# A change to a kernel

A Trainium2 kernel in Tile. Each change is traced through the code before it is run; then its result is given, and at the end why.

## The inputs

The reference program's inputs, by name, type and shape:

~~~text
L0_attn_a_x: float32 [8, 512, 256]
L0_attn_a_Wq: float32 [256, 256]
L0_attn_a_bq: float32 [256]
L0_attn_a_Wk: float32 [256, 256]
L0_attn_a_bk: float32 [256]
L0_attn_a_Wv: float32 [256, 256]
L0_attn_a_bv: float32 [256]
L0_attn_a_Wo: float32 [256, 256]
L0_attn_a_bo: float32 [256]
L0_attn_b_scale1: float32 [256]
L0_attn_b_scale2: float32 [256]
L0_attn_b_wq: float32 [256, 256]
L0_attn_b_wk: float32 [256, 256]
L0_attn_b_wv: float32 [256, 256]
L0_attn_b_wg1: float32 [16, 256]
L0_attn_b_bg1: float32 [16]
L0_attn_b_wg2: float32 [256, 16]
L0_attn_b_bg2: float32 [256]
L0_attn_b_wog: float32 [256, 256]
L0_attn_b_bog: float32 [256]
L0_attn_b_wo: float32 [256, 256]
L0_attn_b_w_gate: float32 [1024, 256]
L0_attn_b_w_up: float32 [1024, 256]
L0_attn_b_w_down: float32 [256, 1024]
L0_ffn_router_w: float32 [16, 256]
L0_ffn_router_b: float32 [16]
L0_ffn_w1: float32 [1024, 256]
L0_ffn_b1: float32 [1024]
L0_ffn_w2: float32 [256, 1024]
L0_ffn_b2: float32 [256]
~~~

## The kernel

This version passes the check below. Parts that the changes do not touch are left out, as marked.

~~~python
import functools
import itertools
from contextlib import ExitStack
import concourse.bass as bass
import concourse.tile as tile
from concourse import mybir
from concourse.masks import make_block_diagonal, make_identity
from concourse._compat import with_exitstack
F32 = mybir.dt.float32
BF16 = mybir.dt.bfloat16
AF = mybir.ActivationFunctionType
ALU = mybir.AluOpType
AX = mybir.AxisListType
PSUM = bass.MemoryType.PSUM
P = 128
NB = 8
L = 512
D = 256
H = 16
DH = 16
NC2 = D // P
NG = 4
U = int(0.6 * L)
DFF = 1024
NF = DFF // P
NBLK = 16
TOPK = NBLK // 4
GATE_TEMP = 16.0
LN_EPS = 1e-5
RMS_EPS = 1e-6
REPL = -(2.0**127)
SENT = -(2.0**126)
MASKED = -1e38
@with_exitstack
def block_kernel(ctx: ExitStack, tc: tile.TileContext, t: dict, out: bass.AP):
    nc = tc.nc
    keep = ctx.enter_context(tc.tile_pool(name="keep", bufs=1))
    xres = keep.tile([P, NB, 4, D], F32, name="xres")
    x_in = t["L0_attn_a_x"].rearrange("b (k p) d -> p b k d", p=P)
    out_v = out.rearrange("b (k p) d -> p b k d", p=P)
    nc.sync.dma_start(out=xres[:, 0], in_=x_in[:, 0])
    ident = keep.tile([P, P], F32, name="ident")
    make_identity(nc, ident)
    eps = keep.tile([P, 1], F32, name="eps")
    nc.gpsimd.memset(eps, LN_EPS)
    def stats(pool, srcs, n, tag):
        st = pool.tile([P, n, 6], F32, tag=tag + "_st", name=tag + "_st")
        mv = pool.tile([P, n, 2], F32, tag=tag + "_mv", name=tag + "_mv")
        rs = pool.tile([P, n], F32, tag=tag + "_rs", name=tag + "_rs")
        for i, src in enumerate(srcs):
            nc.vector.bn_stats(st[:, i, :], src)
            nc.vector.bn_aggr(mv[:, i, :], st[:, i, :])
        nc.scalar.activation(rs, mv[:, :, 1], AF.Sqrt, bias=eps)
        nc.vector.reciprocal(rs, rs)
        return mv, rs
    def normalize(dst, src, mv, rs, i):
        nc.vector.tensor_scalar(
            dst, src, mv[:, i, 0:1], rs[:, i : i + 1], ALU.subtract, ALU.mult
        )
    def load_chunked(pool, name, src, eng):
        n = src.shape[0] // P
        w = pool.tile([P, n, src.shape[1]], F32, tag=name, name=name)
        eng.dma_start(out=w, in_=src.rearrange("(c p) m -> p c m", p=P))
        return w
    def load(pool, name, src, eng):
        w = pool.tile(list(src.shape), F32, tag=name, name=name)
        eng.dma_start(out=w, in_=src)
        return w
    def load_rows(pool, name, src, eng):
        n = src.shape[0]
        w = pool.tile([P, n], F32, tag=name, name=name)
        eng.dma_start(out=w, in_=src.partition_broadcast(P))
        return w
    share = ctx.enter_context(tc.tile_pool(name="share", bufs=1))
    with ExitStack() as outer:
        a_out = outer.enter_context(tc.tile_pool(name="a_out", bufs=1))
        ps_e = outer.enter_context(tc.tile_pool(name="a_e", bufs=3, space=PSUM))
        ps_m = outer.enter_context(tc.tile_pool(name="a_m", bufs=3, space=PSUM))
        ps_f = outer.enter_context(tc.tile_pool(name="a_f", bufs=1, space=PSUM))
        ps_acc = outer.enter_context(tc.tile_pool(name="a_acc", bufs=1, space=PSUM))
        def bank(name):
            return ps_e.tile([P, 512], F32, tag="e", name=name)
        def bank_m(name):
            return ps_m.tile([P, 512], F32, tag="m", name=name)
        def bank_f(name):
            return ps_f.tile([P, 512], F32, tag="f", name=name)
        def acc(name):
            return ps_acc.tile([P, 512], F32, tag="acc", name=name)
        outC = [
            share.tile([P, NC2, L], F32, tag="wide", name=f"outC{b}", bufs=8)
            for b in range(NB)
        ]
        den = a_out.tile([P, L], F32, name="den")
        neg = a_out.tile([P, L], F32, name="neg")
        mx = a_out.tile([P, 4, NB * H], F32, name="mx")
        work = a_out.tile([P, L + 8], F32, name="work")
        m8 = a_out.tile([P, 8], F32, name="m8")
        with ExitStack() as inner:
            a1 = inner.enter_context(tc.tile_pool(name="a1", bufs=1))
            a2 = inner.enter_context(tc.tile_pool(name="a2", bufs=2))
            def load_heads(name, src, eng):
                wp = load_chunked(a1, name + "_pad", src, eng)
                w = a1.tile([P, NC2, D], F32, name=name)
                nc.gpsimd.tensor_copy(
                    w.rearrange("p c (h d) -> p (c h) d", d=DH),
                    wp.rearrange("p c (h q) -> p (c h) q", q=32)[:, :, 0:DH],
                )
                return w
            def load_head_column(name, src, eng):
                w = a1.tile([P, NC2], F32, name=name)
                for h in range(H):
                    r = 16 * (h % 8)
                    eng.dma_start(
                        out=w[r : r + DH, h // 8 : h // 8 + 1],
                        in_=src[32 * (h % 4) : 32 * (h % 4) + DH, h // 4 : h // 4 + 1],
                    )
                return w
            wq = load_heads("wq", t["a_Wq_pad"], nc.scalar)
            wk = load_heads("wk", t["a_Wk_pad"], nc.scalar)
            wv = load_chunked(a1, "wv", t["L0_attn_a_Wv"], nc.scalar)
            bq = load_head_column("bq", t["a_bq_pad"], nc.sync)
            bk = load_head_column("bk", t["a_bk_pad"], nc.sync)
            bv = load_rows(a1, "bv", t["L0_attn_a_bv"], nc.scalar)
            bo = load_rows(a1, "bo", t["L0_attn_a_bo"], nc.scalar)
            for b in range(1, NB):
                nc.sync.dma_start(out=xres[:, b], in_=x_in[:, b])
            head_of = a1.tile([P, 4], F32, name="head_of")
            nc.gpsimd.memset(head_of, 1.0)
            nc.gpsimd.affine_select(
                out=head_of, in_=head_of, compare_op=ALU.is_ge, fill=0.0,
                base=0, pattern=[[-32, 4]], channel_multiplier=1,
            )
            nc.gpsimd.affine_select(
                out=head_of, in_=head_of, compare_op=ALU.is_ge, fill=0.0,
                base=DH - 1, pattern=[[32, 4]], channel_multiplier=-1,
            )
            own = a1.tile([P, 2], F32, name="own")
            one = a1.tile([P, 2], F32, name="one")
            kept = a1.tile([P, 2], F32, name="kept")
            nc.vector.tensor_reduce(own[:, 0:1], head_of, AX.X, ALU.add)
            nc.vector.tensor_scalar(own[:, 1:2], own[:, 0:1], -1.0, 1.0, ALU.mult, ALU.add)
            for e in range(2):
                nc.vector.tensor_reduce(
                    one[:, e : e + 1], ident[:, DH * (1 - e) :: 32], AX.X, ALU.add
                )
            nc.vector.tensor_scalar(kept, one, -1.0, 1.0, ALU.mult, ALU.add)
            vas = []
            for i in range(3):
                va = a1.tile([P, 4 * H // 2, 2, 32], F32, tag=f"va{i}", name=f"va{i}")
                nc.gpsimd.memset(va, 0.0)
                nc.gpsimd.memset(va[:, :, 0, DH : DH + 1], 1.0)
                nc.gpsimd.memset(va[:, :, 1, 0:1], 1.0)
                vas.append(va)
            ln = {}
            for b in range(2):
                mv, rs = stats(a1, [xres[:, b, k, :] for k in range(4)], 4, f"ln{b}")
                for k in range(4):
                    ln[b, k] = (mv[:, k, 0:1], rs[:, k : k + 1])
            def later_stats():
                n = 4 * (NB - 2)
                sm = a1.tile([P, n], F32, name="ln_sm")
                mean = a1.tile([P, n], F32, name="ln_mean")
                rs = a1.tile([P, n], F32, name="ln_rs")
                tiles = [(b, k) for b in range(2, NB) for k in range(4)]
                for i, (b, k) in enumerate(tiles):
                    junk = a2.tile([P, D], F32, tag="junk", name="junk")
                    nc.scalar.activation(
                        junk, xres[:, b, k, :], AF.Identity, accum_out=sm[:, i : i + 1]
                    )
                    if i % 4 == 3:
                        yield
                nc.gpsimd.tensor_scalar(sm, sm, -1.0 / D, None, ALU.mult)
                nc.gpsimd.tensor_scalar(mean, sm, -1.0, None, ALU.mult)
                for i, (b, k) in enumerate(tiles):
                    junk = a2.tile([P, D], F32, tag="junk", name="junk")
                    nc.scalar.activation(
                        junk, xres[:, b, k, :], AF.Square, bias=sm[:, i : i + 1],
                        accum_out=rs[:, i : i + 1],
                    )
                    if i % 4 == 3:
                        yield
                nc.scalar.activation(rs, rs, AF.Sqrt, bias=eps, scale=1.0 / D)
                nc.vector.reciprocal(rs, rs)
                for i, (b, k) in enumerate(tiles):
                    ln[b, k] = (mean[:, i : i + 1], rs[:, i : i + 1])
            fronts = {}
            def front(b, pick):
                xn = a2.tile([P, 4, D], F32, tag="xn", name=f"xn{b}", bufs=1)
                for k in range(4):
                    mean, rs = ln[b, k]
                    nc.vector.tensor_scalar(
                        xn[:, k, :], xres[:, b, k, :], mean, rs, ALU.subtract, ALU.mult
                    )
                nc.gpsimd.tensor_tensor(
                    xres[:, b], xres[:, b],
                    bo.unsqueeze(1).to_broadcast([P, 4, D]), ALU.add,
                )
                xnT = a2.tile([P, NC2, L], F32, tag="xnT", name=f"xnT{b}")
                xsum = a2.tile([P, NC2], F32, tag="xsum", name=f"xsum{b}")
                for c in range(NC2):
                    ps = pick(f"xnT_ps{b}")
                    for k in range(4):
                        nc.tensor.transpose(
                            ps[:, bass.ts(k, P)], xn[:, k, bass.ts(c, P)], ident
                        )
                    nc.scalar.activation(
                        xnT[:, c, :], ps, AF.Identity, accum_out=xsum[:, c : c + 1]
                    )
                    yield
                qs = [
                    a2.tile([P, NC2, L], F32, tag=f"q{e}", name=f"q{e}_{b}", bufs=3)
                    for e in range(2)
                ]
                ks = [
                    a2.tile([P, NC2, L], F32, tag=f"k{e}", name=f"k{e}_{b}", bufs=3)
                    for e in range(2)
                ]
                va = vas[b % 3]
                fronts[b] = (qs, ks, va)
                kb = a2.tile([P, 2, NC2], F32, tag="kb", name=f"kb{b}")
                def project(ps, w, m, c):
                    nc.tensor.matmul(
                        ps, w[:, c, bass.ts(m, P)], xnT[:, c, :],
                        start=(c == 0), stop=(c == NC2 - 1),
                    )
                for m in range(NC2):
                    ps = pick(f"q_ps{b}")
                    for c in range(NC2):
                        project(ps, wq, m, c)
                        if c == 0:
                            yield
                    for e in range(2):
                        nc.vector.tensor_scalar(
                            qs[e][:, m, :], ps, bq[:, m : m + 1], own[:, e : e + 1],
                            ALU.add, ALU.mult,
                        )
                    yield
                    if m == 0:
                        pm = pick(f"km_ps{b}")
                        for mm in range(NC2):
                            for c in range(NC2):
                                nc.tensor.matmul(
                                    pm[:, mm : mm + 1], wk[:, c, bass.ts(mm, P)],
                                    xsum[:, c : c + 1],
                                    start=(c == 0), stop=(c == NC2 - 1),
                                )
                        km = a2.tile([P, NC2], F32, tag="km", name=f"km{b}")
                        nc.vector.scalar_tensor_tensor(
                            km, pm[:, 0:NC2], 1.0 / L, bk, ALU.mult, ALU.add
                        )
                        nc.vector.tensor_tensor(km, bk, km, ALU.subtract)
                        for e in range(2):
                            nc.vector.tensor_scalar(
                                kb[:, e, :], km, kept[:, e : e + 1], one[:, e : e + 1],
                                ALU.mult, ALU.add,
                            )
                        yield
                    ps = pick(f"k_ps{b}")
                    for c in range(NC2):
                        project(ps, wk, m, c)
                        if c == 0:
                            yield
                    for e in range(2):
                        nc.scalar.activation(
                            ks[e][:, m, :], ps, AF.Identity,
                            bias=kb[:, e, m : m + 1], scale=kept[:, e : e + 1],
                        )
                    yield
                for kp in range(2):
                    ps = pick(f"v_ps{b}")
                    for i in range(2):
                        for c in range(NC2):
                            nc.tensor.matmul(
                                ps[:, bass.ts(i, D)],
                                xnT[:, c, bass.ts(2 * kp + i, P)],
                                wv[:, c, :],
                                start=(c == 0), stop=(c == NC2 - 1),
# ... lines 278 to 280 left out
                    for e in range(2):
                        nc.vector.tensor_tensor(
                            va[:, 16 * kp : 16 * kp + 16, e, DH * e : DH * e + DH].rearrange(
                                "p (k x) d -> p k x d", k=2
                            ),
                            ps.rearrange("p (k x e d) -> p k x e d", k=2, e=2, d=DH)[:, :, :, e, :],
                            bv.rearrange("p (x e d) -> p x e d", e=2, d=DH)[:, :, e, :]
                            .unsqueeze(1).to_broadcast([P, 2, H // 2, DH]),
                            ALU.add,
                        )
                    yield
            def place_maxima(b, qs, ks, va):
                pt = bank_f(f"mxT_ps{b}")
                for k in range(4):
                    nc.tensor.transpose(
                        pt[0:H, bass.ts(k, P)], mx[:, k, b * H : (b + 1) * H], ident
                    )
                negT = a2.tile([H, L], F32, tag="negT", name=f"negT{b}")
                nc.scalar.mul(negT, pt[0:H, :], -1.0)
                for e in range(2):
                    for m in range(NC2):
                        nc.sync.dma_start(
                            out=qs[e][DH * (1 - e) :: 32, m, :],
                            in_=negT[8 * e + 4 * m : 8 * e + 4 * m + 4, :],
                        )
                nc.sync.dma_start(out=neg[b * H : (b + 1) * H, :], in_=negT)
            def max_one(b, m, e, k, j, pick):
                qs, ks, _ = fronts[b]
                rows = bass.ts(j, 32)
                r = b * H + 8 * e + 4 * m + j
                s = pick(f"s1_{b}")
                nc.tensor.matmul(
                    s, qs[e][rows, m, bass.ts(k, P)], ks[e][rows, m, :], start=True, stop=True
                )
                nc.vector.tensor_reduce(mx[:, k, r : r + 1], s, AX.X, ALU.max)
            def exp_one(b, m, e, kt, j, pick):
                qs, ks, _ = fronts[b]
                rows = bass.ts(j, 32)
                s = pick(f"s2_{b}")
                nc.tensor.matmul(
                    s, ks[e][rows, m, bass.ts(kt, P)], qs[e][rows, m, :], start=True, stop=True
                )
                ex = a2.tile([P, L], F32, tag="e", name=f"e{b}", bufs=10)
                nc.scalar.activation(ex, s, AF.Exp, scale=1.0 / DH**0.5)
                return ex
            def weigh(av, m, e, kt, es, va):
                for j in range(4):
                    nc.tensor.matmul(
                        av[32 * j : 32 * j + 32, :],
                        va[:, 8 * kt + 4 * m + j, e, :],
                        es[j],
                        start=(kt == 0), stop=(kt == 3),
                    )
            def take(b, m, e, av):
                st = a2.tile([P, L], F32, tag=f"st{e}", name=f"st{e}_{b}")
                nc.scalar.copy(st, av)
                r = b * H + 8 * e + 4 * m
                nc.scalar.dma_start(out=den[r : r + 4, :], in_=st[DH * (1 - e) :: 32, :])
                o = own[:, e : e + 1]
                if e == 0:
                    nc.gpsimd.tensor_scalar(outC[b][:, m, :], st, o, o, ALU.mult, ALU.mult)
                else:
                    nc.gpsimd.tensor_scalar(st, st, o, o, ALU.mult, ALU.mult)
                    nc.gpsimd.tensor_tensor(
                        outC[b][:, m, :], outC[b][:, m, :], st, ALU.add
                    )
            def top_queries():
                nc.vector.memset(work[:, L : L + 8], SENT)
                nc.vector.tensor_copy(work[:, 0:L], neg[:, ::-1])
                left = L - U
                while left > 0:
                    nc.vector.max(out=m8, in_=work[:, 0:L])
                    if left < 8:
                        nc.vector.memset(m8[:, left:8], SENT)
                    nc.vector.match_replace(
                        out=work, in_to_replace=m8, in_values=work, imm_value=REPL
                    )
                    left -= 8
            steps = [
                (b, g // 2, g % 2, k) for b in range(NB) for g in range(4) for k in range(4)
            ]
            LAG = 18
            picks = itertools.cycle((bank, bank_m))
            first = front(0, lambda name: next(picks)(name))
            for _ in range(7):
                next(first)
            pieces = itertools.chain(first, front(1, bank_f))
            others = later_stats()
            av = None
            behind = None
            for n in range(len(steps) + LAG + 1):
                ahead = steps[n] if n < len(steps) else None
                here = steps[n - LAG] if 0 <= n - LAG < len(steps) else None
                if n >= 16 and ahead is not None and ahead[1:] == (0, 0, 0):
                    pieces = front(ahead[0] + 1, bank_f) if ahead[0] + 1 < NB else iter(())
                es = [None] * 4
                for half in range(2):
                    for i in range(4):
                        if here is not None and (i % 2 == half or ahead is None):
                            if ahead is not None or i // 2 == half:
                                pick = bank if ahead is not None or i % 2 == 0 else bank_m
                                es[i] = exp_one(*here, i, pick)
                        if ahead is not None and (i % 2 != half or here is None):
                            if here is not None or i // 2 == half:
                                pick = bank_m if here is not None or i % 2 else bank
                                max_one(*ahead, i, pick)
                    if half == 0 and behind is not None:
                        (b, m, e, kt), done = behind
                        if kt == 0:
                            av = acc(f"av{b}")
                        weigh(av, m, e, kt, done, fronts[b][2])
                        if kt == 3:
                            take(b, m, e, av)
                behind = (here, es) if here is not None else None
                next(pieces, None)
                if n < 16:
                    next(pieces, None)
                    next(others, None)
                if ahead is not None and ahead[1:] == (1, 1, 3):
                    place_maxima(ahead[0], *fronts[ahead[0]])
                    if ahead[0] == NB - 1:
                        top_queries()
        wpool = ctx.enter_context(tc.tile_pool(name="wpool", bufs=1, side="right"))
        wo_a = wpool.tile([P, NC2, D], F32, name="wo_a")
        for h in range(H):
            r = 16 * (h % 8)
            nc.scalar.dma_start(
                out=wo_a[r : r + DH, h // 8, :], in_=t["a_Wo_pad"][32 * h : 32 * h + DH, :]
            )
        rw = wpool.tile([P, NC2, 32], F32, name="rw")
        nc.gpsimd.memset(rw, 0.0)
        nc.sync.dma_start(
            out=rw[:, :, 0:NBLK], in_=t["f_router_wT"].rearrange("(c p) e -> p c e", p=P)
        )
        rb = load_rows(wpool, "rb", t["L0_ffn_router_b"], nc.sync)
        w1 = load_chunked(wpool, "w1", t["f_w1T"], nc.sync)
        b1 = load(wpool, "b1", t["f_b1c"], nc.sync)
        w2 = load_chunked(wpool, "w2", t["f_w2T"], nc.sync)
        b2 = load_rows(wpool, "b2", t["L0_ffn_b2"], nc.sync)
        i32 = wpool.tile([P, 32], F32, name="i32")
        nc.vector.tensor_reduce(
            i32, ident.rearrange("p (i r) -> p r i", r=32), AX.X, ALU.add
        )
        with tc.tile_pool(name="a_tail", bufs=2) as tail:
            spread = tail.tile([P, 2, NC2, P], F32, tag="spread", name="spread", bufs=1)
            for u in range(2):
                for m in range(NC2):
                    for e in range(2):
                        r = 16 * u + 8 * e + 4 * m
                        nc.gpsimd.tensor_copy(
                            spread[:, u, m, :].rearrange("p (j e d) -> p j e d", e=2, d=DH)[
                                :, :, e, :
                            ],
                            i32[:, r : r + 4].unsqueeze(2).to_broadcast([P, 4, DH]),
                        )
            nrm = tail.tile([P, L], F32, tag="nrm", name="nrm", bufs=1)
            rden = tail.tile([P, L], F32, tag="rden", name="rden", bufs=1)
            nc.vector.reciprocal(rden, den)
            nc.vector.scalar_tensor_tensor(
                nrm, work[:, 0:L][:, ::-1], REPL, rden, ALU.not_equal, ALU.mult
            )
            for u in range(2):
                for m in range(NC2):
                    for i in range(4):
                        b = 2 * i + u
                        rows = bass.ts(i, 32)
                        ps = (bank if i % 2 else bank_m)(f"nrm_ps{b}")
                        nc.tensor.matmul(
                            ps, spread[rows, u, m, :], nrm[rows, :], start=True, stop=True
                        )
                        nc.vector.tensor_tensor(
                            outC[b][:, m, :], outC[b][:, m, :], ps, ALU.mult
                        )
    blk_of = wpool.tile([NBLK, DFF], BF16, name="blk_of")
# ... lines 455 to 463 left out
    sel = wpool.tile([P, 2 * NBLK], F32, name="sel")
    nc.gpsimd.memset(sel, 0.0)
    for g in range(2):
        rows = bass.ts(g, 64)
        nc.gpsimd.tensor_copy(sel[rows, bass.ts(g, NBLK)], i32[rows, 0:NBLK])
    ones_h = wpool.tile([P, P], F32, name="ones_h")
    make_block_diagonal(nc, ones_h, DH)
    gather_h = wpool.tile([P, 32], F32, name="gather_h")
    nc.gpsimd.memset(gather_h, 0.0)
    nc.gpsimd.tensor_scalar(gather_h[:, 0 : P // DH], ones_h[:, ::DH], 1.0 / DH, None, ALU.mult)
    spread_h = wpool.tile([P, P], F32, name="spread_h")
    nc.gpsimd.tensor_copy(
        spread_h.rearrange("p (h d) -> p h d", d=DH),
        i32[:, 0 : P // DH].unsqueeze(2).to_broadcast([P, P // DH, DH]),
    )
    q_wk = load_chunked(wpool, "q_wk", t["b_wkT"], nc.sync)
    q_wq = load_chunked(wpool, "q_wq", t["b_wqT"], nc.sync)
    q_wv = load_chunked(wpool, "q_wv", t["b_wvT"], nc.sync)
    q_wog = load_chunked(wpool, "q_wog", t["b_wogT"], nc.sync)
    q_wo = load_chunked(wpool, "q_wo", t["b_woT"], nc.sync)
    q_wg1 = wpool.tile([P, NC2, 32], F32, name="q_wg1")
    q_wg2 = wpool.tile([64, D], F32, name="q_wg2")
    q_bg1 = wpool.tile([64, 1], F32, name="q_bg1")
    for w in (q_wg1, q_wg2, q_bg1):
        nc.gpsimd.memset(w, 0.0)
    nc.sync.dma_start(
        out=q_wg1[:, :, 0:DH], in_=t["b_wg1T"].rearrange("(c p) e -> p c e", p=P)
    )
    for g in range(2):
        nc.sync.dma_start(out=q_wg2[32 * g : 32 * g + DH, :], in_=t["b_wg2T"])
        nc.sync.dma_start(out=q_bg1[32 * g : 32 * g + DH, :], in_=t["b_bg1c"])
    q_bg2 = load(wpool, "q_bg2", t["b_bg2c"], nc.sync)
    q_bog = load(wpool, "q_bog", t["b_bogc"], nc.sync)
    scale1 = load(wpool, "scale1", t["b_scale1c"], nc.sync)
    scale2 = load(wpool, "scale2", t["b_scale2c"], nc.sync)
    w_gate = load_chunked(wpool, "w_gate", t["b_w_gateT"], nc.sync)
    w_up = load_chunked(wpool, "w_up", t["b_w_upT"], nc.sync)
    w_down = load_chunked(wpool, "w_down", t["b_w_downT"], nc.sync)
    nc.gpsimd.tensor_scalar(q_bg2, q_bg2, 1.0 / GATE_TEMP, None, ALU.mult)
    vm = wpool.tile([P, NC2 * H], F32, name="vm")
    wv_heads = q_wv.rearrange("p c (h d) -> p (c h) d", d=DH)
    nc.vector.tensor_reduce(vm, wv_heads, AX.X, ALU.add)
    nc.vector.tensor_scalar(vm, vm, 1.0 / DH, None, ALU.mult)
    nc.vector.tensor_tensor(
        wv_heads, wv_heads, vm.unsqueeze(2).to_broadcast([P, NC2 * H, DH]), ALU.subtract
    )
    ps_h = ctx.enter_context(tc.tile_pool(name="r_h", bufs=3, space=PSUM))
    ps_y = ctx.enter_context(tc.tile_pool(name="r_y", bufs=2, space=PSUM))
    ps_l = ctx.enter_context(tc.tile_pool(name="r_l", bufs=3, space=PSUM))
    post = ctx.enter_context(tc.tile_pool(name="post", bufs=2, reuse_waits="tile"))
    def bank_h(name):
        return ps_h.tile([P, 512], F32, tag="h", name=name)
    def bank_y(name):
        return ps_y.tile([P, 512], F32, tag="y", name=name)
    def bank_l(name):
        return ps_l.tile([P, 512], F32, tag="l", name=name)
    G4 = NB // 2
    def between(units, pieces, n):
        done = 0
        for i, unit in enumerate(units):
            unit()
            while done < n * (i + 1) // len(units):
                next(pieces, None)
                done += 1
        for _ in pieces:
            pass
    def tokens(k, b, n=2):
        return xres[:, b : b + n, k, :]
    def pairs(y):
        return y.rearrange("p (b d) -> p b d", d=D)
    def slice_stats(k):
        return stats(post, [xres[:, b, k, :] for b in range(NB)], NB, "ln")
    def small(tag):
        return post.tile([P, NB], F32, tag=tag, name=tag)
    def shift_of(mean, rs, tag):
        s = small(tag)
        nc.vector.scalar_tensor_tensor(s, mean, -1.0, rs, ALU.mult, ALU.mult)
        return s
    def scaled(src, rs, shift, b):
        dst = post.tile([P, D], F32, tag="row", name="row", bufs=6)
        if shift is None:
            nc.scalar.activation(dst, src, AF.Copy, scale=rs[:, b : b + 1])
        else:
            nc.scalar.activation(
                dst, src, AF.Identity, scale=rs[:, b : b + 1], bias=shift[:, b : b + 1]
            )
        return dst
    def to_channels(rows, dst, scale):
        for c in range(NC2):
            ps = bank_l("chT_ps")
            for i in range(G4):
                nc.tensor.transpose(ps[:, bass.ts(i, P)], rows[i][:, bass.ts(c, P)], ident)
            if scale is not None:
                nc.scalar.activation(dst[:, c, :], ps, AF.Copy, scale=scale[:, c : c + 1])
            elif c == 0:
                nc.vector.tensor_copy(dst[:, c, :], ps)
            else:
                nc.scalar.copy(dst[:, c, :], ps)
            yield
    def channels(name):
        return post.tile([P, NC2, 512], F32, tag="chT", name=name, bufs=7)
    def out_projection(k):
        def unit(b):
            y = bank_y("ao_ps")
            for i in range(2):
                for m in range(NC2):
                    nc.tensor.matmul(
                        y[:, bass.ts(i, D)], outC[b + i][:, m, bass.ts(k, P)], wo_a[:, m, :],
                        start=(m == 0), stop=(m == NC2 - 1),
                    )
            nc.vector.tensor_tensor(tokens(k, b), tokens(k, b), pairs(y), ALU.add)
        return [functools.partial(unit, b) for b in range(0, NB, 2)]
    ready = {}
    ROUTE = 10
    def route(k, key):
        mv, rs = slice_stats(k)
# ... lines 580 to 597 left out
        lgT = post.tile([P, 512], F32, tag="m", name="lgT", bufs=3)
# ... lines 599 to 606 left out
        pr = post.tile(full, F32, tag="pr", name="pr")
# ... lines 608 to 619 left out
        prob = post.tile([P, NB, NBLK + 4], F32, tag="prob", name="prob")
# ... lines 621 to 624 left out
        top = post.tile([P, NB, 8], F32, tag="top", name="top")
# ... lines 626 to 638 left out
        mT = post.tile([NBLK, 2, 512], BF16, tag="mT", name="mT")
# ... lines 640 to 646 left out
    def down(h, w, k, g, u, last):
        b = G4 * g + 2 * u
        y = []
        def unit(i, half):
            if i == 0 and half == 0:
                y.append(bank_y("y_ps"))
            for f in range(NF // 2 * half, NF // 2 * (half + 1)):
                nc.tensor.matmul(
                    y[0][:, bass.ts(i, D)], h[f][:, bass.ts(2 * u + i, P)], w[:, f, :],
                    start=(f == 0), stop=(f == NF - 1),
                )
            if i == 1 and half == 1:
                nc.vector.tensor_tensor(tokens(k, b), tokens(k, b), pairs(y[0]), ALU.add)
                if last:
                    nc.sync.dma_start(out=out_v[:, b : b + 2, k, :], in_=tokens(k, b))
        return [functools.partial(unit, i, half) for i in range(2) for half in range(2)]
    def hidden():
        return post.tile([P, 512], F32, tag="h", name="h", bufs=10)
# ... lines 665 to 711 left out
    def wide(name):
        return share.tile([P, NB, P], F32, tag="wide", name=name, bufs=8)
    def flat(ap):
        return ap.rearrange("p b l -> p (b l)")
    def gla(k):
        mv, rs = slice_stats(k)
# ... lines 718 to 738 left out
        gh = post.tile([64, 512], F32, tag="gh", name="gh", bufs=1)
        nc.scalar.activation(gh, ps[0:64, :], AF.Silu, bias=q_bg1)
        yield
        def project(w, m, g):
            ps = bank_l("proj_ps")
            for c in range(NC2):
                nc.tensor.matmul(
                    ps, w[:, c, bass.ts(m, P)], rT[g][:, c, :],
                    start=(c == 0), stop=(c == NC2 - 1),
                )
            return ps
        def part(x, g):
            return flat(x)[:, bass.ts(g, 512)]
        gates = []
        def gate(m):
            gt = wide("gate")
            gates.append(gt)
            for g in range(2):
                nc.scalar.activation(
                    part(gt, g), project(q_wog, m, g), AF.Silu, bias=q_bog[:, m : m + 1]
                )
                yield
        outs = []
        def heads(m):
# ... lines 763 to 786 left out
            def weights(n):
                d, s, e = chunks[n]
                if d > 0:
                    nc.gpsimd.tensor_tensor(
                        kd[:, s - d : e - d, :], kd[:, s - d : e - d, :], al[:, s:e, :],
                        ALU.mult,
                    )
                mm = post.tile([P, G4, P], F32, tag="m", name="m", bufs=3)
                nc.vector.tensor_tensor(
                    mm[:, 0 : e - s, :], qt[:, s:e, :], kd[:, s - d : e - d, :], ALU.mult
                )
                ms[n] = mm
            weights(0)
            for n, (d, s, e) in enumerate(chunks):
# ... lines 801 to 808 left out
                else:
                    tmp = post.tile([P, G4, P], F32, tag="tmp", name="tmp")
# ... lines 811 to 836 left out
        sd = post.tile([P, 512], F32, tag="sd", name="sd", bufs=1)
        nc.scalar.activation(sd, ps, AF.Sqrt, bias=eps)
# ... lines 839 to 853 left out
        for b in range(0, NB, 2):
# ... lines 855 to 861 left out
            z = post.tile([P, 2, D], F32, tag="z", name="z", bufs=4)
# ... lines 863 to 870 left out
        mv, _ = None, None
        st = post.tile([P, NB, 6], F32, tag="z_st", name="z_st")
        mv = post.tile([P, NB, 2], F32, tag="z_mv", name="z_mv")
# ... lines 874 to 893 left out
    GLA = 76
    def chain(*gens):
        return itertools.chain(*gens)
    def some(gen, n):
        return itertools.islice(gen, n)
# ... lines 899 to 913 left out
def kernel(**inputs):
# ... lines 915 to 917 left out
    def heads_apart(w):
        p = np.zeros((w.shape[0], NG, 4, 32), w.dtype)
        p[..., :DH] = w.reshape(w.shape[0], NG, 4, DH)
        return p.reshape(w.shape[0], NG * P)
    def column(v):
        return v.reshape(-1, P).T
# ... lines 924 to 943 left out
    for name, v in given.items():
        v = np.ascontiguousarray(v)
        arrays[f"in_{name}"] = v
        aps[name] = nc.dram_tensor(
            f"in_{name}", v.shape, mybir.dt.from_np(v.dtype), kind="ExternalInput"
        ).ap()
    out = nc.dram_tensor("out_0", (NB, L, D), F32, kind="ExternalOutput").ap()
# ... lines 951 to 955 left out
~~~

## The check

Each version is built for the chip and then run in the instruction-level simulator with its race detector on. The run must end, and the outputs must be finite and agree with the reference within bounds. A version can fail by a data race, a semaphore race, a deadlock, NaN or inf, wrong values, a read of memory that it has not written, or a refusal by the build. The simulator fills memory that was never written with NaN and refuses most reads of bytes that still belong to an earlier tile. Tile gives a tile its slot at its first write; tiles of one tag take their slots in the order in which the code first writes them, while other ready work may be reordered; a deadlock over slots is found when the kernel is built.

## Change 1, to the kernel above

~~~diff
--- before.py
+++ after.py
@@ -43,6 +43,7 @@
     make_identity(nc, ident)
     eps = keep.tile([P, 1], F32, name="eps")
     nc.gpsimd.memset(eps, LN_EPS)
+    root = keep.tile([P, 1], F32, name="root")
     def stats(pool, srcs, n, tag):
         st = pool.tile([P, n, 6], F32, tag=tag + "_st", name=tag + "_st")
         mv = pool.tile([P, n, 2], F32, tag=tag + "_mv", name=tag + "_mv")
@@ -92,7 +93,7 @@
         ]
         den = a_out.tile([P, L], F32, name="den")
         neg = a_out.tile([P, L], F32, name="neg")
-        mx = a_out.tile([P, 4, NB * H], F32, name="mx")
+        mx = a_out.tile([P, NB, 4, 4 * 4], F32, name="mx")
         work = a_out.tile([P, L + 8], F32, name="work")
         m8 = a_out.tile([P, 8], F32, name="m8")
         with ExitStack() as inner:
@@ -108,21 +109,23 @@
                 return w
             def load_head_column(name, src, eng):
                 w = a1.tile([P, NC2], F32, name=name)
-                for h in range(H):
-                    r = 16 * (h % 8)
+                for g in range(NG):
+                    r = 64 * (g % 2)
                     eng.dma_start(
-                        out=w[r : r + DH, h // 8 : h // 8 + 1],
-                        in_=src[32 * (h % 4) : 32 * (h % 4) + DH, h // 4 : h // 4 + 1],
+                        out=w[r : r + 64, g // 2 : g // 2 + 1],
+                        in_=src.rearrange("(j q) g -> j q g", q=32)[:, 0:DH, g : g + 1],
                     )
                 return w
             wq = load_heads("wq", t["a_Wq_pad"], nc.scalar)
             wk = load_heads("wk", t["a_Wk_pad"], nc.scalar)
             wv = load_chunked(a1, "wv", t["L0_attn_a_Wv"], nc.scalar)
+            nc.scalar.activation(root, eps, AF.Sqrt)
+            nc.sync.dma_start(out=xres[:, 1], in_=x_in[:, 1])
             bq = load_head_column("bq", t["a_bq_pad"], nc.sync)
             bk = load_head_column("bk", t["a_bk_pad"], nc.sync)
-            bv = load_rows(a1, "bv", t["L0_attn_a_bv"], nc.scalar)
-            bo = load_rows(a1, "bo", t["L0_attn_a_bo"], nc.scalar)
-            for b in range(1, NB):
+            bo = load_rows(a1, "bo", t["L0_attn_a_bo"], nc.sync)
+            bv = load_rows(a1, "bv", t["L0_attn_a_bv"], nc.sync)
+            for b in range(2, NB):
                 nc.sync.dma_start(out=xres[:, b], in_=x_in[:, b])
             head_of = a1.tile([P, 4], F32, name="head_of")
             nc.gpsimd.memset(head_of, 1.0)
@@ -152,37 +155,23 @@
                 nc.gpsimd.memset(va[:, :, 1, 0:1], 1.0)
                 vas.append(va)
             ln = {}
-            for b in range(2):
-                mv, rs = stats(a1, [xres[:, b, k, :] for k in range(4)], 4, f"ln{b}")
-                for k in range(4):
-                    ln[b, k] = (mv[:, k, 0:1], rs[:, k : k + 1])
-            def later_stats():
-                n = 4 * (NB - 2)
-                sm = a1.tile([P, n], F32, name="ln_sm")
-                mean = a1.tile([P, n], F32, name="ln_mean")
-                rs = a1.tile([P, n], F32, name="ln_rs")
-                tiles = [(b, k) for b in range(2, NB) for k in range(4)]
-                for i, (b, k) in enumerate(tiles):
-                    junk = a2.tile([P, D], F32, tag="junk", name="junk")
-                    nc.scalar.activation(
-                        junk, xres[:, b, k, :], AF.Identity, accum_out=sm[:, i : i + 1]
-                    )
-                    if i % 4 == 3:
+            def batch_stats(batches):
+                n = 4 * len(batches)
+                st = a2.tile([P, n, 6], F32, tag="ln_st", name="ln_st")
+                mv = a1.tile([P, n, 2], F32, tag=f"ln_mv{n}_{batches[0]}", name="ln_mv")
+                rs = a1.tile([P, n], F32, tag=f"ln_rs{n}_{batches[0]}", name="ln_rs")
+                for i in range(n):
+                    nc.vector.bn_stats(st[:, i, :], xres[:, batches[i // 4], i % 4, :])
+                    nc.vector.bn_aggr(mv[:, i, :], st[:, i, :])
+                    if i < n - 1:
                         yield
-                nc.gpsimd.tensor_scalar(sm, sm, -1.0 / D, None, ALU.mult)
-                nc.gpsimd.tensor_scalar(mean, sm, -1.0, None, ALU.mult)
-                for i, (b, k) in enumerate(tiles):
-                    junk = a2.tile([P, D], F32, tag="junk", name="junk")
-                    nc.scalar.activation(
-                        junk, xres[:, b, k, :], AF.Square, bias=sm[:, i : i + 1],
-                        accum_out=rs[:, i : i + 1],
-                    )
-                    if i % 4 == 3:
-                        yield
-                nc.scalar.activation(rs, rs, AF.Sqrt, bias=eps, scale=1.0 / D)
+                nc.scalar.activation(rs, mv[:, :, 1], AF.Sqrt, bias=eps)
                 nc.vector.reciprocal(rs, rs)
-                for i, (b, k) in enumerate(tiles):
-                    ln[b, k] = (mean[:, i : i + 1], rs[:, i : i + 1])
+                for i in range(n):
+                    ln[batches[i // 4], i % 4] = (mv[:, i, 0:1], rs[:, i : i + 1])
+                yield
+            for _ in batch_stats([0]):
+                pass
             fronts = {}
             def front(b, pick):
                 xn = a2.tile([P, 4, D], F32, tag="xn", name=f"xn{b}", bufs=1)
@@ -289,30 +278,33 @@
                             ALU.add,
                         )
                     yield
-            def place_maxima(b, qs, ks, va):
+            def place_maxima(b, g):
+                e, m = g // 2, g % 2
+                q = fronts[b][0][e]
                 pt = bank_f(f"mxT_ps{b}")
+                nc.tensor.transpose(pt[0:16, 0:P], mx[:, b, g, :], ident)
+                negT = a2.tile([16, P], F32, tag="negT", name=f"negT{b}")
+                nc.scalar.mul(negT, pt[0:16, 0:P], -1.0)
+                r = b * H + 4 * g
                 for k in range(4):
-                    nc.tensor.transpose(
-                        pt[0:H, bass.ts(k, P)], mx[:, k, b * H : (b + 1) * H], ident
-                    )
-                negT = a2.tile([H, L], F32, tag="negT", name=f"negT{b}")
-                nc.scalar.mul(negT, pt[0:H, :], -1.0)
-                for e in range(2):
-                    for m in range(NC2):
-                        nc.sync.dma_start(
-                            out=qs[e][DH * (1 - e) :: 32, m, :],
-                            in_=negT[8 * e + 4 * m : 8 * e + 4 * m + 4, :],
-                        )
-                nc.sync.dma_start(out=neg[b * H : (b + 1) * H, :], in_=negT)
+                    nc.sync.dma_start(
+                        out=q[DH * (1 - e) :: 32, m, bass.ts(k, P)],
+                        in_=negT[4 * k : 4 * k + 4, :],
+                    )
+                    nc.sync.dma_start(
+                        out=neg[r : r + 4, bass.ts(k, P)], in_=negT[4 * k : 4 * k + 4, :]
+                    )
             def max_one(b, m, e, k, j, pick):
                 qs, ks, _ = fronts[b]
                 rows = bass.ts(j, 32)
-                r = b * H + 8 * e + 4 * m + j
                 s = pick(f"s1_{b}")
                 nc.tensor.matmul(
                     s, qs[e][rows, m, bass.ts(k, P)], ks[e][rows, m, :], start=True, stop=True
                 )
-                nc.vector.tensor_reduce(mx[:, k, r : r + 1], s, AX.X, ALU.max)
+                r = 4 * k + j
+                nc.vector.tensor_reduce(
+                    mx[:, b, 2 * e + m, r : r + 1], s, AX.X, ALU.max
+                )
             def exp_one(b, m, e, kt, j, pick):
                 qs, ks, _ = fronts[b]
                 rows = bass.ts(j, 32)
@@ -356,50 +348,87 @@
                         out=work, in_to_replace=m8, in_values=work, imm_value=REPL
                     )
                     left -= 8
+            FIRST, LAST = 6, 14
             steps = [
                 (b, g // 2, g % 2, k) for b in range(NB) for g in range(4) for k in range(4)
             ]
-            LAG = 18
-            picks = itertools.cycle((bank, bank_m))
-            first = front(0, lambda name: next(picks)(name))
-            for _ in range(7):
+            maxima = [(s, j) for s in steps for j in (1, 3, 0, 2)]
+            issued = 0
+            queue = []
+            def some_maxima(n, pick):
+                nonlocal issued
+                for s, j in maxima[issued : issued + n]:
+                    max_one(*s, j, pick(j))
+                    issued += 1
+                    if s[3] == 3 and j == 2:
+                        b, g = s[0], 2 * s[1] + s[2]
+                        place_maxima(b, g)
+                        if (b, g) == (NB - 1, 3):
+                            top_queries()
+            both = itertools.cycle((bank, bank_m))
+            first = front(0, lambda name: next(both)(name))
+            next(first)
+            for _ in batch_stats([1]):
+                pass
+            for _ in range(6):
                 next(first)
             pieces = itertools.chain(first, front(1, bank_f))
-            others = later_stats()
+            of_batch = 0
+            done = 0
+            roots = itertools.chain(batch_stats([2, 3]), batch_stats([4, 5, 6, 7]))
+            behind = None
+            def finish(item):
+                nonlocal av
+                (b, m, e, kt), done = item
+                if kt == 0:
+                    av = acc(f"av{b}")
+                weigh(av, m, e, kt, done, fronts[b][2])
+                if kt == 3:
+                    take(b, m, e, av)
             av = None
-            behind = None
-            for n in range(len(steps) + LAG + 1):
-                ahead = steps[n] if n < len(steps) else None
-                here = steps[n - LAG] if 0 <= n - LAG < len(steps) else None
-                if n >= 16 and ahead is not None and ahead[1:] == (0, 0, 0):
-                    pieces = front(ahead[0] + 1, bank_f) if ahead[0] + 1 < NB else iter(())
+            for n in range(len(steps) + FIRST + 1):
+                here = steps[n - FIRST] if 0 <= n - FIRST < len(steps) else None
                 es = [None] * 4
-                for half in range(2):
-                    for i in range(4):
-                        if here is not None and (i % 2 == half or ahead is None):
-                            if ahead is not None or i // 2 == half:
-                                pick = bank if ahead is not None or i % 2 == 0 else bank_m
-                                es[i] = exp_one(*here, i, pick)
-                        if ahead is not None and (i % 2 != half or here is None):
-                            if here is not None or i // 2 == half:
-                                pick = bank_m if here is not None or i % 2 else bank
-                                max_one(*ahead, i, pick)
-                    if half == 0 and behind is not None:
-                        (b, m, e, kt), done = behind
-                        if kt == 0:
-                            av = acc(f"av{b}")
-                        weigh(av, m, e, kt, done, fronts[b][2])
-                        if kt == 3:
-                            take(b, m, e, av)
+                if here is None and issued < len(maxima):
+                    some_maxima(4, lambda j: bank if j % 2 else bank_m)
+                elif issued == len(maxima):
+                    if here is not None:
+                        for i in range(4):
+                            es[i] = exp_one(*here, i, bank if i % 2 else bank_m)
+                    if behind is not None:
+                        finish(behind)
+                else:
+                    lead = issued // 4 - (n - FIRST)
+                    for half in range(2):
+                        odd = maxima[issued][1] % 2 if issued < len(maxima) else half
+                        for i in range(2):
+                            j = 2 * i + (1 - odd if half == 0 else first_odd)
+                            if half == 0:
+                                first_odd = odd
+                            es[j] = exp_one(*here, j, bank)
+                            some_maxima(1, lambda j: bank_m)
+                        if half == 0:
+                            if n % 4 == 0 and lead < LAST:
+                                some_maxima(2, lambda j: bank_m)
+                            if behind is not None:
+                                finish(behind)
                 behind = (here, es) if here is not None else None
-                next(pieces, None)
-                if n < 16:
+                if n % 2 == 0 or n >= 14:
+                    next(roots, None)
+                at = min(issued, len(maxima) - 1)
+                b = maxima[at][0][0]
+                if b != of_batch:
+                    for _ in pieces:
+                        pass
+                    of_batch, done = b, 0
+                    pieces = front(b + 1, bank_f) if b + 1 < NB else iter(())
+                if b == 0:
                     next(pieces, None)
-                    next(others, None)
-                if ahead is not None and ahead[1:] == (1, 1, 3):
-                    place_maxima(ahead[0], *fronts[ahead[0]])
-                    if ahead[0] == NB - 1:
-                        top_queries()
+                    next(pieces, None)
+                    continue
+                while done < 16 * (issued - 64 * b) / 60:
+                    next(pieces, None)
+                    done += 1
         wpool = ctx.enter_context(tc.tile_pool(name="wpool", bufs=1, side="right"))
         wo_a = wpool.tile([P, NC2, D], F32, name="wo_a")
         for h in range(H):
~~~

### Trace

1. The diff, in order.
- `root`: new [P,1] tile in `keep`.
- `mx`: [P,4,128] becomes [P,NB,4,16].
- `load_head_column`: 4 DMAs of 64 rows replace 16 DMAs of 16 rows.
- Load order: Sqrt into `root`, `xres[:,1]` moved forward, `bo` and `bv` on sync, loop from 2.
- `stats` and `later_stats` give way to the generator `batch_stats`, with tags `ln_st` (a2, 2 slots), `ln_mv{n}_{b}` and `ln_rs{n}_{b}`.
- `place_maxima(b, g)`: one transpose of 16 columns into bank f, `negT` [16,P], 8 DMAs.
- `max_one`: writes `mx[:, b, 2*e+m, 4*k+j]`.
- Main loop: `FIRST=6`, `LAST=14`, the `maxima` list, `some_maxima`, `finish`, and a new pacing of `roots` and `pieces`.

2. `root` is written by `nc.scalar.activation(root, eps, AF.Sqrt)`. Its input `eps` is written earlier by the memset. Nothing reads `root`.

3. `mx` held 4·128 = 512 floats and now holds 8·4·16 = 512 floats, so space is unchanged.

4. Does the column load keep its layout? Head h = 4g+j formerly went to row 16·(h%8), column h//8, from source row 32j, column g. For g=3: r=64 and column 1, and j=2 lands at 64+32=96. The old rule gives h=14, 16·6=96, column 1, source row 64, column 3. The same holds for g=0, j=0. The output is [64,1] against an input of [4,16,1], 64 elements in one order on each side. Whether the builder takes the differing ranks is not shown. The rearranged side is DRAM, so no partition rule is touched on SBUF.

5. Are `bo`, `bv` and `xres[:,b]` written before use? All loads are traced before `front(0)`. Only the queue and the order of these loads change, and Tile places the waits.

6. `batch_stats([0])` runs to its end before `front` is defined, so `ln[0,k]` exists. `batch_stats([1])` runs after one `next(first)`. That piece is in `front(0)` and touches only `xres[:,0]`, while batch 1 is read raw. `front(1)` adds `bo` to `xres[:,1]` later. The four `ln_st` tiles share two slots of at most 16·6·4 = 384 bytes, and no `ln_st` is read after its generator ends. `ln_mv4_0`, `ln_mv4_1`, `ln_mv8_2` and `ln_mv16_4` have separate tags, so the saved `ln` slices stay alive.

7. Is `ln[2,k]` set when `front(2)` begins? A generator over n tiles takes n calls to set `ln`. `roots` advances at n=0,2,4,6,8,10,12,14, so the eighth call is at n=14. `issued` runs 4 per trip to 24 at n=5, then 28 (n=6), 32 (7), 38 (8, with two extra since lead is 6), 42, 46, 50 (11), 56 (12), 60, 64 (14). The switch to b=1 is at n=14, after `next(roots, None)`. `front(2)` takes its first step at n=15, where `issued` is 68. Batches 4 to 7 are set at n=30, while `front(4)` begins after 192 maxima, near n=42. The pace is tight but holds.

8. Parity in the mixed branch: `maxima` uses j order 1,3,0,2. With odd=1, half 0 gives j=0,2 and half 1 uses `first_odd`=1, giving j=1,3. With odd=0 the halves swap. All four `es` are filled, and `first_odd` is set in half 0 before half 1 reads it.

9. Is `front(0)` far enough for the first maxima? Seven pieces cover xnT (2), q for m=0 (2), km (1) and k for m=0 (2). Steps 0 to 7 have m=0. By n=3 another six to eight pieces have run, past k for m=1. The v part has lines 278 to 280 left out, and nothing here rests on them.

10. Bank f has one slot. At n=6 the pieces of `front(1, bank_f)` reach `k_ps1` after its c=0 matmul, which stays open across the yield. At n=7 `place_maxima` asks for another bank f before the c=1 matmul is traced. Is that a cycle? The old slot's release needs the c=1 matmul and its ScalarE evacuations. Those need `xnT`, `wk`, `kb` and `kept`, and none of them needs `pt`. They are ready work that may move ahead of the blocked transpose, so the printed lines show no closed cycle.

11. Now the index of a group. `steps` is `(b, g // 2, g % 2, k)`, and both `max_one(b, m, e, k, ...)` and `exp_one` unpack it as (b, m, e, k). So s[1] is m and s[2] is e. `max_one` writes slot `2 * e + m`. `place_maxima` decodes `e, m = g // 2, g % 2`, which is the same slot order 2e+m. The call, however, builds `b, g = s[0], 2 * s[1] + s[2]`, which is 2m+e. Do the two agree? For (m,e)=(0,0) both are 0 and for (1,1) both are 3. For (0,1) the maxima go to slot 2 while the call passes g=1. For (1,0) they go to slot 1 while the call passes g=2.

12. By hand, batch 0:
- Maxima 0 to 15 are step group (m=0,e=0) and fill `mx[:,0,0,0:16]`. At `issued`=16 (n=3), `place_maxima(0,0)` reads slot 0, which is written.
- Maxima 16 to 31 are (m=0,e=1) and fill `mx[:,0,2,0:16]`. At `issued`=32 (n=7), `place_maxima(0,1)` runs `nc.tensor.transpose(pt[0:16, 0:P], mx[:, b, g, :], ident)` on `mx[:,0,1,:]`.
- Slot 1 is written only by (m=1,e=0), maxima 32 to 47, traced afterwards.

13. Could anything else have filled `mx[:,0,1,:]`? There is no memset of `mx`, and the only writer is the `tensor_reduce` in `max_one`. Could the scheduler run the later reductions first? They are traced after the read, so Tile orders them behind it as write-after-read. `mx` sits in `a_out` with one slot, opened before `a1` and `a2`, so no earlier tile of the kernel is seen to have used those bytes. They are therefore the simulator's NaN fill.

14. Consequence: all 16 columns of the transpose input are NaN on all 128 partitions. `pt[0:16, 0:P]` is NaN, and `nc.scalar.mul` reads it for `negT`. The DMAs would put `negT` into `qs[0][16::32, 1, :]` and into `neg` rows 4 to 7. Those q rows would then enter the (m=1,e=0) score matmuls, where one NaN row of the contraction would spoil every score.

15. A second effect: exp steps for (m=0,e=1) run at n=10 to 13. Their rows are placed only by g=2 at `issued`=48, which is n=11, so the n=10 step uses q without its maxima. That alone would be a fault of values, but it comes later than step 14.

16. Remaining places: `finish` declares `av` nonlocal and it is assigned in the enclosing function. `top_queries` runs at (7, 3), the last group in either numbering. The 8 DMAs per group cover q and `neg` in full blocks of 128 columns, with negT rows 4k..4k+3 matching r = 4k+j.

17. Weighing: the rank mismatch of step 4 and the open bank of step 10 are only possible refusals. The read of step 12 is certain on every schedule and comes in the first batch. It is a read of unwritten bytes that shows itself as NaN on the way, first in the transpose. The forecast is a NaN failure, with the unwritten-read class as the near alternative.

Verdict before the run: it produces NaN or inf (chance of passing: 3 in 100).

### Result

The version produced NaN or inf.

~~~text
NonfiniteError: mxT_ps0_454 has 2048 nan elements, 100%
~~~

## Trying a fix

Steps 11 to 13 found this fault: `mxT_ps0` is the `pt` of batch 0, and 2048 is its 16 rows by 128 columns, the transpose of unwritten `mx[:, 0, 1, :]`. The call must supply g = 2e+m, which every index in `place_maxima` already assumes.

~~~diff
--- before.py
+++ after.py
@@ -362,5 +362,5 @@
                     issued += 1
                     if s[3] == 3 and j == 2:
-                        b, g = s[0], 2 * s[1] + s[2]
+                        b, g = s[0], 2 * s[2] + s[1]
                         place_maxima(b, g)
                         if (b, g) == (NB - 1, 3):
~~~

The groups finish in the order g = 0, 2, 1, 3, each after its 16 columns of `mx` are written. Placement at `issued` 16, 32, 48 and 64 falls at n = 3, 7, 11 and 14, before the exps at n = 6, 10, 14 and 18. Group 3 still ends batch 7, so `top_queries` runs last. The open bank f across a yield remains the main risk, but its closing matmul does not need the transpose. A pass is likely. Chance of passing: 89 in 100.

The patched version passed the check.

The run confirms that the call and `max_one` now agree on the slot, and that the open bank f does not stop the build; the patched version was not run on a chip. The patch cures the fault, gives up no overlap and keeps the change whole. The same line also cures step 15's late maxima, so the printed code shows no other place to mend. The left-out lines 278 to 280 stay unread.

## Why change 1 failed

The rule that decides the case is that bytes must be written before they are read. It comes from the code's own order of writer and reader; the NaN fill comes from the stated check. Before the change, `place_maxima` ran once a batch, after its last maximum, and took all H columns, so no group index could choose an unwritten part.

Step 15 has a second rule: a group's maxima must be placed before its exponentials are traced, since Tile orders a later write behind an earlier read.

A chip, not run, would be harmed: stale bytes would become the maxima for m=1, e=0 in `negT`, in q and in `neg`, which `top_queries` ranks. In batch 0 the first exponentials for m=0, e=1 would also lack their maxima.

The trace in hindsight. The forecast of a NaN failure was right. Steps 11 and 12 decided it, and they hold. Recounted, `issued` is 24 at n=5, 38 at n=8, 50 at n=11 and 64 at n=14, all as traced.

Step 10's position of `front(1, bank_f)` at n=6 rested on the left-out lines 278 to 280, since the piece count of `front(0)` depends on them. The first result settles the doubts of steps 4 and 10: the version reached the simulator, so the build accepted the reshaped column load and found no deadlock over slots.

Step 15 names only the exponentials of n=10, but the first two of n=11 are also traced before the placement: `issued` enters that trip at 46 and reaches 48 after the second of them.

To carry over. When a change rebuilds a combined index from an unnamed tuple such as `s[1]`, `s[2]`, unpack it as its consumers do and compare writer and reader slots for the unequal pairs (0,1) and (1,0), since the equal pairs agree either way.
